# First one-hot table: its load split by columns, its remainder steps reordered

A Trainium2 kernel in raw Bass, reviewed for correctness before it was run.

## The reference

~~~python
import numpy as np
import jax
import jax.numpy as jnp
def _softmax(x, axis=-1):
    return jax.nn.softmax(x, axis=axis)
def _gelu(x):
    return jax.nn.gelu(x, approximate=True)
def _silu(x):
    return jax.nn.silu(x)
def _sigmoid(x):
    return jax.nn.sigmoid(x)
def _layernorm(x, axis=-1, eps=1e-05):
    m = jnp.mean(x, axis=axis, keepdims=True)
    v = jnp.var(x, axis=axis, keepdims=True)
    return (x - m) / jnp.sqrt(v + eps)
def _scatter_add(tgt, idx, src, axis=0):
    return tgt.at[idx].add(src)
def _segment_sum(src, seg, n):
    return jax.ops.segment_sum(src, seg, n)
kernel_name = 'mk_dlrm_tower_d1_rec_r8_e07e4a'
def setup_inputs(seed: int=0):
    np.random.seed(seed)
    _w = jnp.asarray
    def _rec_inputs():
        import jax
        import jax.numpy as jnp
        _tk = jax.random.key(seed)
        dense_ctx = jax.random.normal(jax.random.fold_in(_tk, 190), (512, 16), jnp.float32)
        ids = jnp.stack([jax.random.randint(jax.random.fold_in(_tk, 200 + f), (512,), 0, v, jnp.int32) for f, v in enumerate([1250, 12500, 1250, 1250, 1000, 1000, 1000, 12500, 12500, 125000, 1000, 1250, 12500, 12500, 1000, 1250, 12500, 1250, 1000, 1250, 12500, 12500, 1000, 1000, 1000, 1250, 1250])], axis=1)
        tbl_0 = 0.05 * jax.random.normal(jax.random.fold_in(_tk, 500 + 0), (1250, 128), jnp.float32)
        tbl_1 = 0.05 * jax.random.normal(jax.random.fold_in(_tk, 500 + 1), (12500, 128), jnp.float32)
        tbl_2 = 0.05 * jax.random.normal(jax.random.fold_in(_tk, 500 + 2), (1250, 128), jnp.float32)
        tbl_3 = 0.05 * jax.random.normal(jax.random.fold_in(_tk, 500 + 3), (1250, 128), jnp.float32)
        tbl_4 = 0.05 * jax.random.normal(jax.random.fold_in(_tk, 500 + 4), (1000, 128), jnp.float32)
        tbl_5 = 0.05 * jax.random.normal(jax.random.fold_in(_tk, 500 + 5), (1000, 128), jnp.float32)
        tbl_6 = 0.05 * jax.random.normal(jax.random.fold_in(_tk, 500 + 6), (1000, 128), jnp.float32)
        tbl_7 = 0.05 * jax.random.normal(jax.random.fold_in(_tk, 500 + 7), (12500, 128), jnp.float32)
        tbl_8 = 0.05 * jax.random.normal(jax.random.fold_in(_tk, 500 + 8), (12500, 128), jnp.float32)
        tbl_9 = 0.05 * jax.random.normal(jax.random.fold_in(_tk, 500 + 9), (125000, 128), jnp.float32)
        tbl_10 = 0.05 * jax.random.normal(jax.random.fold_in(_tk, 500 + 10), (1000, 128), jnp.float32)
        tbl_11 = 0.05 * jax.random.normal(jax.random.fold_in(_tk, 500 + 11), (1250, 128), jnp.float32)
        tbl_12 = 0.05 * jax.random.normal(jax.random.fold_in(_tk, 500 + 12), (12500, 128), jnp.float32)
        tbl_13 = 0.05 * jax.random.normal(jax.random.fold_in(_tk, 500 + 13), (12500, 128), jnp.float32)
        tbl_14 = 0.05 * jax.random.normal(jax.random.fold_in(_tk, 500 + 14), (1000, 128), jnp.float32)
        tbl_15 = 0.05 * jax.random.normal(jax.random.fold_in(_tk, 500 + 15), (1250, 128), jnp.float32)
        tbl_16 = 0.05 * jax.random.normal(jax.random.fold_in(_tk, 500 + 16), (12500, 128), jnp.float32)
        tbl_17 = 0.05 * jax.random.normal(jax.random.fold_in(_tk, 500 + 17), (1250, 128), jnp.float32)
        tbl_18 = 0.05 * jax.random.normal(jax.random.fold_in(_tk, 500 + 18), (1000, 128), jnp.float32)
        tbl_19 = 0.05 * jax.random.normal(jax.random.fold_in(_tk, 500 + 19), (1250, 128), jnp.float32)
        tbl_20 = 0.05 * jax.random.normal(jax.random.fold_in(_tk, 500 + 20), (12500, 128), jnp.float32)
        tbl_21 = 0.05 * jax.random.normal(jax.random.fold_in(_tk, 500 + 21), (12500, 128), jnp.float32)
        tbl_22 = 0.05 * jax.random.normal(jax.random.fold_in(_tk, 500 + 22), (1000, 128), jnp.float32)
        tbl_23 = 0.05 * jax.random.normal(jax.random.fold_in(_tk, 500 + 23), (1000, 128), jnp.float32)
        tbl_24 = 0.05 * jax.random.normal(jax.random.fold_in(_tk, 500 + 24), (1000, 128), jnp.float32)
        tbl_25 = 0.05 * jax.random.normal(jax.random.fold_in(_tk, 500 + 25), (1250, 128), jnp.float32)
        tbl_26 = 0.05 * jax.random.normal(jax.random.fold_in(_tk, 500 + 26), (1250, 128), jnp.float32)
        _rk = jax.random.fold_in(_tk, 7)
        W_top1 = 0.0521996 * jax.random.normal(jax.random.fold_in(_tk, 801), (367, 512), jnp.float32)
        W_top2 = 0.0441942 * jax.random.normal(jax.random.fold_in(_tk, 802), (512, 256), jnp.float32)
        W_top3 = 0.0625 * jax.random.normal(jax.random.fold_in(_tk, 803), (256, 1), jnp.float32)
        b_top1 = jnp.zeros((512,), jnp.float32)
        b_top2 = jnp.zeros((256,), jnp.float32)
        return (dense_ctx, ids, tbl_0, tbl_1, tbl_2, tbl_3, tbl_4, tbl_5, tbl_6, tbl_7, tbl_8, tbl_9, tbl_10, tbl_11, tbl_12, tbl_13, tbl_14, tbl_15, tbl_16, tbl_17, tbl_18, tbl_19, tbl_20, tbl_21, tbl_22, tbl_23, tbl_24, tbl_25, tbl_26, W_top1, b_top1, W_top2, b_top2, W_top3)
    dense_ctx, ids, tbl_0, tbl_1, tbl_2, tbl_3, tbl_4, tbl_5, tbl_6, tbl_7, tbl_8, tbl_9, tbl_10, tbl_11, tbl_12, tbl_13, tbl_14, tbl_15, tbl_16, tbl_17, tbl_18, tbl_19, tbl_20, tbl_21, tbl_22, tbl_23, tbl_24, tbl_25, tbl_26, W_top1, b_top1, W_top2, b_top2, W_top3 = _rec_inputs()
    def _L0_rec_setup():
        import jax, jax.numpy as jnp
        import numpy as np
        key = jax.random.key(seed)
        B, F, D = (2048, 27, 128)
        inputs = jax.random.normal(key, (B, F, D), dtype=jnp.float32)
        return {'inputs': inputs, 'num_feas': F}
    _L0_rec_all = _L0_rec_setup()
    _L0_rec_in = {k: v for k, v in _L0_rec_all.items() if k in ()}
    del _L0_rec_all
    return {'dense_ctx': dense_ctx, 'ids': ids, 'tbl_0': tbl_0, 'tbl_1': tbl_1, 'tbl_2': tbl_2, 'tbl_3': tbl_3, 'tbl_4': tbl_4, 'tbl_5': tbl_5, 'tbl_6': tbl_6, 'tbl_7': tbl_7, 'tbl_8': tbl_8, 'tbl_9': tbl_9, 'tbl_10': tbl_10, 'tbl_11': tbl_11, 'tbl_12': tbl_12, 'tbl_13': tbl_13, 'tbl_14': tbl_14, 'tbl_15': tbl_15, 'tbl_16': tbl_16, 'tbl_17': tbl_17, 'tbl_18': tbl_18, 'tbl_19': tbl_19, 'tbl_20': tbl_20, 'tbl_21': tbl_21, 'tbl_22': tbl_22, 'tbl_23': tbl_23, 'tbl_24': tbl_24, 'tbl_25': tbl_25, 'tbl_26': tbl_26, 'W_top1': W_top1, 'b_top1': b_top1, 'W_top2': W_top2, 'b_top2': b_top2, 'W_top3': W_top3}
def reference(dense_ctx, ids, tbl_0, tbl_1, tbl_2, tbl_3, tbl_4, tbl_5, tbl_6, tbl_7, tbl_8, tbl_9, tbl_10, tbl_11, tbl_12, tbl_13, tbl_14, tbl_15, tbl_16, tbl_17, tbl_18, tbl_19, tbl_20, tbl_21, tbl_22, tbl_23, tbl_24, tbl_25, tbl_26, W_top1, b_top1, W_top2, b_top2, W_top3):
    import jax
    import jax.numpy as jnp
    def _L0_rec_ref(inputs, num_feas):
        import jax, jax.numpy as jnp
        import numpy as np
        dot_products = jnp.einsum('bnd,bmd->bnm', inputs, inputs)
        r, c = np.tril_indices(num_feas, k=-1)
        flat_interactions = dot_products[:, c, r]
        return flat_interactions
    e = jnp.stack([tbl_0[ids[:, 0]], tbl_1[ids[:, 1]], tbl_2[ids[:, 2]], tbl_3[ids[:, 3]], tbl_4[ids[:, 4]], tbl_5[ids[:, 5]], tbl_6[ids[:, 6]], tbl_7[ids[:, 7]], tbl_8[ids[:, 8]], tbl_9[ids[:, 9]], tbl_10[ids[:, 10]], tbl_11[ids[:, 11]], tbl_12[ids[:, 12]], tbl_13[ids[:, 13]], tbl_14[ids[:, 14]], tbl_15[ids[:, 15]], tbl_16[ids[:, 16]], tbl_17[ids[:, 17]], tbl_18[ids[:, 18]], tbl_19[ids[:, 19]], tbl_20[ids[:, 20]], tbl_21[ids[:, 21]], tbl_22[ids[:, 22]], tbl_23[ids[:, 23]], tbl_24[ids[:, 24]], tbl_25[ids[:, 25]], tbl_26[ids[:, 26]]], axis=1)
    z = _L0_rec_ref(e, 27)
    z = z.reshape(z.shape[0], -1)
    h = jnp.concatenate([z, dense_ctx], axis=1)
    h = jnp.maximum(h @ W_top1 + b_top1, 0.0)
    h = jnp.maximum(h @ W_top2 + b_top2, 0.0)
    y = h @ W_top3
    return y
_drawn_inputs = setup_inputs
def setup_inputs(seed=0):
    import zlib
    import numpy as np
    out = dict(_drawn_inputs(seed))
    spreads = {'b_top1': (0.0, 0.1), 'b_top2': (0.0, 0.1)}
    factors = {}
    for name, (base, spread) in spreads.items():
        noise = np.random.default_rng([zlib.crc32(name.encode()), seed]).standard_normal(out[name].shape)
        drawn = base * np.exp(spread * noise) if base else spread * noise
        out[name] = jnp.asarray(drawn.astype(out[name].dtype))
    for name, factor in factors.items():
        out[name] = (out[name] * factor).astype(out[name].dtype)
    return out
~~~

## The kernel before

This version passed the check below.

~~~python
import numpy as np
import concourse.bass as bass
from concourse import mybir
from contextlib import ExitStack
B = 512
F = 27
D = 128
ND = 16
H1, H2 = 512, 256
P = 128
T = B // P
SLOT = 32
GS = P // SLOT
GROUPS = P // GS
UNIT = 8
GB = 3
HS = 2
HM = HS * SLOT
HN = HS * F
UNITS = GROUPS // UNIT
BANK = 512
HALF = (F - 1) // 2
MERGED = HALF + 1
TURNED = HALF * SLOT
ROWS = HALF * F + HALF
KC = 3
KL = ROWS - (KC - 1) * P
assert 0 < KL and KL + ND <= P
CR = 125
CA = CR // 16 * 16
ROWS_OH = {4: 1000, 5: 1000, 6: 1000, 10: 1000, 14: 1000, 18: 1000, 22: 1000, 23: 1000, 24: 1000, 0: 1250, 2: 1250,
           3: 1250}
ONEHOT = list(ROWS_OH)
X = len(ONEHOT)
CHS = [r // CR for r in ROWS_OH.values()]
CHM = max(CHS)
KINDS = sorted(set(CHS))
ACT_CS = X * [1]
DVE_CS = [ch - a for ch, a in zip(CHS, ACT_CS)]
NT = 4
LOWS = 4
GATHERED = [f for f in range(F) if f not in ONEHOT]
NG = len(GATHERED)
ORDER = ONEHOT + GATHERED
TRANS = 4
TG = [(a, min(a + TRANS, NG)) for a in range(0, NG, TRANS)]
TG_LAST = TG[:-1] + [(TG[-1][0], NG - 1), (NG - 1, NG)]
def groups_of(t):
    return TG_LAST if t == T - 1 else TG
EB = 3
MC = H1 // P
MC2 = H2 // P
WARM = 4
COPIES = 16
DVE_TAKES = [(2, 3), (3, 1), (3, 2), (3, 4)]
BETWEEN = [0, 0, 1, 1, 0, 1, 0, 1, 1, 0, 1, 1]
EARLY_TR = sum(BETWEEN)
assert len(BETWEEN) == X
def fill_order():
    groups = [("tr", t, g) for t in range(T) for g in range(len(groups_of(t)))]
    order = []
    for n in range(X):
        order.append(("oh", n))
        order += groups[:BETWEEN[n]]
        groups = groups[BETWEEN[n]:]
    return order + groups
def tower(nc, ids, ids_t, dense_t, tbls, w1, w2, cols, pick, y):
    fp32, f32r, i32, i16 = mybir.dt.float32, mybir.dt.float32r, mybir.dt.int32, mybir.dt.int16
    ALU = mybir.AluOpType
    ACT = mybir.ActivationFunctionType
    FILLS = fill_order()
    FILL_NO = {w: i for i, w in enumerate(FILLS)}
    EARLY = FILLS[:X + EARLY_TR]
    def bank(i):
        return i % 4 if i < len(EARLY) else i % 2
    def before(i):
        return next((j for j in range(i - 1, -1, -1) if bank(j) == bank(i)), None)
    def taker(i):
        return "dve" if FILLS[i][1:] in DVE_TAKES else "act"
    def taken_by(eng, i):
        return sum(taker(j) == eng for j in range(i + 1))
    with ExitStack() as ctx:
        def sb(name, shape, dt=fp32):
            return ctx.enter_context(nc.sbuf_tensor(name, shape, dt))
        def pb(name, shape):
            return ctx.enter_context(nc.psum_tensor(name, shape, fp32))
        def sem(name):
            return ctx.enter_context(nc.semaphore(name))
        ids_sb = sb("ids_sb", [P, T, F], i32)
        ids_bc = sb("ids_bc", [P, NT, B], i16)
        table = sb("table", [CR, NT, CHM * D])
        high = sb("high", [CR, 2, CHM * D], f32r)
        low = sb("low", [CR, 2, CHM * D], f32r)
        onehot = sb("onehot", [CR, 2, CHM, B], f32r)
        row_int = sb("row_int", [P, len(KINDS), CHM], i32)
        row_nos = sb("row_nos", [P, len(KINDS), CHM])
        first = sb("first", [1, 1])
        emb = sb("emb", [P, EB, NG, D])
        embT = sb("embT", [P, T, P, SLOT])
        ident = sb("ident", [P, P])
        prod = sb("prod", [P, 2, GROUPS, MERGED])
        pairs = sb("pairs", [P, 2, TURNED])
        pairsT = sb("pairsT", [P, T, KC, P])
        pick_sb = sb("pick_sb", [P, 3, MERGED], i32)
        w1_sb = sb("w1_sb", [P, KC, H1])
        w2_sb = sb("w2_sb", [P, MC, H2])
        cols_sb = sb("cols_sb", [P, MC + 2 * MC2])
        b1_sb = cols_sb[:, 0:MC]
        b2_sb = cols_sb[:, MC:MC + MC2]
        w3_sb = cols_sb[:, MC + MC2:MC + 2 * MC2]
        h1 = sb("h1", [P, MC, P])
        h2 = sb("h2", [P, MC2, P])
        y_sb = sb("y_sb", [1, B])
        fill = pb("fill", [P, 4, BANK])
        gram_banks = [pb(f"gram{i}", [P, BANK]) for i in range(GB)]
        gram = [g[:, 0:UNIT * HN].rearrange("p (g j) -> p g j", j=HN) for g in gram_banks]
        layer = [fill[:, 2 + i, :] for i in range(2)]
        def sums2(t, m2):
            return (gram_banks[m2] if t == T - 1 else layer[m2])[:, 0:P]
        sums3 = pb("sums3", [1, P])[:]
        ids_in = sem("ids_in")
        idsbc_in = [sem(f"idsbc_in{n}") for n in range(X)]
        table_in = [sem(f"table_in{n}") for n in range(X)]
        pick_in = sem("pick_in")
        w_in = sem("w_in")
        gathered = [[sem(f"gathered{t}_{g}") for g in range(len(groups_of(t)))] for t in range(T)]
        row_made = sem("row_made")
        row_ready = sem("row_ready")
        first_done = sem("first_done")
        ident_zero = sem("ident_zero")
        ident_ready = sem("ident_ready")
        zeros_ready = sem("zeros_ready")
        onehot_v = sem("onehot_v")
        distance_ready = sem("distance_ready")
        onehot_a = sem("onehot_a")
        high_ready = sem("high_ready")
        low_ready = sem("low_ready")
        filled = sem("filled")
        taken_v = sem("taken_v")
        taken_a = sem("taken_a")
        gram_ready = sem("gram_ready")
        prod_a = sem("prod_a")
        merged = sem("merged")
        columns_ready = sem("columns_ready")
        pairs_ready = sem("pairs_ready")
        turned = sem("turned")
        pairsT_a = sem("pairsT_a")
        pairsT_v = sem("pairsT_v")
        layer1_ready = sem("layer1_ready")
        h1_a = sem("h1_a")
        h1_v = sem("h1_v")
        layer2_ready = sem("layer2_ready")
        h2_a = sem("h2_a")
        h2_v = sem("h2_v")
        layer3_ready = sem("layer3_ready")
        y_ready = sem("y_ready")
        y_out = sem("y_out")
        block = ctx.enter_context(nc.Block())
        @block.sync
        def _(sp):
            def load_onehot(n):
                f = ONEHOT[n]
                if n >= NT:
                    sp.wait_ge(filled, FILL_NO[("oh", n - NT)] + 1)
                sp.dma_start(ids_bc[:, n % NT, :], ids_t[:, f:f + 1, :].broadcast_to([COPIES, P // COPIES, B])).then_inc(
                    idsbc_in[n], 16)
                rows = tbls[f].rearrange("(p c) d -> p (c d)", c=CHS[n])
                size = CHS[n] * D
                sp.dma_start(table[0:CA, n % NT, 0:size], rows[0:CA]).then_inc(table_in[n], 16)
                sp.dma_start(table[CA:CR, n % NT, 0:size], rows[CA:CR]).then_inc(table_in[n], 16)
            sp.dma_start(ids_sb[:], ids.rearrange("(t p) f -> p t f", p=P)).then_inc(ids_in, 16)
            for n in range(NT):
                load_onehot(n)
            sp.dma_start(pick_sb[:], pick).then_inc(pick_in, 16)
            for n in range(NT, X):
                load_onehot(n)
            sp.dma_start(w1_sb[:], w1).then_inc(w_in, 16)
            sp.dma_start(w2_sb[:], w2.rearrange("(c p) n -> p c n", p=P)).then_inc(w_in, 16)
            sp.dma_start(cols_sb[:], cols).then_inc(w_in, 16)
            sp.dma_start(pairsT[KL:KL + ND, :, KC - 1, :], dense_t.rearrange("n (t b) -> n t b", t=T)).then_inc(w_in, 16)
            sp.wait_ge(y_ready, T)
            sp.dma_start(y, y_sb[:, :]).then_inc(y_out, 16)
            sp.wait_ge(y_out, 16)
        @block.gpsimd
        def _(pool):
            for k, ch in enumerate(KINDS):
                nc.gpsimd.iota(row_int[:, k, :], pattern=[[1, CHM]], base=0, channel_multiplier=ch).then_inc(row_made, 1)
            nc.gpsimd.memset(ident[:], 0.0).then_inc(ident_zero, 1)
            pool.wait_ge(ident_zero, 1)
            nc.gpsimd.affine_select(out=ident[:], in_=ident[:], compare_op=ALU.not_equal, fill=1.0, base=0,
                                    pattern=[[-1, P]], channel_multiplier=1).then_inc(ident_ready, 1)
            pool.wait_ge(ids_in, 16)
            for t in range(T):
                for g, (a, e) in enumerate(groups_of(t)):
                    if t >= EB:
                        last = max(k for k, group in enumerate(groups_of(t - EB)) if group[0] <= a)
                        pool.wait_ge(filled, FILL_NO[("tr", t - EB, last)] + 1)
                    for n in range(a, e):
                        f = GATHERED[n]
                        nc.gpsimd.indirect_dma_start(
                            out=emb[:, t % EB, n, :], out_offset=None, in_=tbls[f],
                            in_offset=bass.IndirectOffsetOnAxis(ap=ids_sb[:, t, f:f + 1], axis=0),
                        ).then_inc(gathered[t][g], 16)
        def row_no(n, c):
            k = KINDS.index(CHS[n])
            return row_nos[0:CR, k, c:c + 1]
        def take_fill(eng, copy, taken, what):
            i = FILL_NO[what]
            eng.wait_ge(filled, i + 1)
            if what[0] == "oh":
                copy(embT[:, :, :, what[1]].rearrange("p t b -> p (t b)"), fill[:, bank(i), :]).then_inc(taken, 1)
            else:
                _, t, g = what
                a, e = groups_of(t)[g]
                copy(embT[:, t, :, X + a:X + e],
                     fill[:, bank(i), 0:(e - a) * P].rearrange("p (n b) -> p b n", b=P)).then_inc(taken, 1)
        @block.vector
        def _(dve):
            def make_onehot(n):
                if n >= 2:
                    dve.wait_ge(filled, FILL_NO[("oh", n - 2)] + 1)
                dve.wait_ge(idsbc_in[n], 16)
                for c in range(DVE_CS[n]):
                    nc.vector.tensor_scalar(onehot[:, n % 2, c, :], ids_bc[0:CR, n % NT, :], row_no(n, c),
                                            None, ALU.is_equal).then_inc(onehot_v, 1)
                    k = c - (DVE_CS[n] - LOWS)
                    if k >= 0:
                        dve.wait_ge(high_ready, 2 * n + 1 + k // (LOWS // 2))
                        size = CHS[n] * D // LOWS
                        a, e = k * size, (k + 1) * size
                        nc.vector.tensor_tensor(low[:, n % 2, a:e], table[:, n % NT, a:e],
                                                high[:, n % 2, a:e].bitcast(fp32), ALU.subtract).then_inc(low_ready, 1)
            def take_transposes(*groups):
                for t, g in groups:
                    if taker(FILL_NO[("tr", t, g)]) == "dve":
                        take_fill(dve, nc.vector.tensor_copy, taken_v, ("tr", t, g))
            def take_products(t, u):
                i = t * UNITS + u
                dve.wait_ge(prod_a, i + 1)
                for k, col in enumerate((HALF, F, F + HALF)):
                    if k > 0:
                        dve.wait_ge(merged, 3 * i + k)
                    nc.vector.copy_predicated(prod[:, t % 2, u * UNIT:(u + 1) * UNIT, :],
                                              pick_sb[:, k, :].unsqueeze(1).broadcast_to([P, UNIT, MERGED]),
                                              gram[i % GB][:, :, col:col + MERGED]).then_inc(merged, 1)
            def turn(t):
                dve.wait_ge(merged, 3 * UNITS * (t + 1))
                if t >= 2:
                    dve.wait_ge(turned, t - 1)
                by_column = prod[:, t % 2, :, :].rearrange("p g c -> p c g")
                nc.vector.transpose(pairs[:, t % 2, :].rearrange("p (i c) -> p c i", c=HALF),
                                    by_column[:, 0:HALF, :]).then_inc(columns_ready, 1)
                dve.wait_ge(columns_ready, t + 1)
                nc.vector.transpose(pairs[:, t % 2, HALF * F:HALF * F + SLOT],
                                    by_column[:, HALF, :]).then_inc(pairs_ready, 1)
            def take_turned(t):
                dve.wait_ge(turned, t + 1)
                nc.vector.tensor_copy(pairsT[0:KL, t, KC - 1, :], layer[1][0:KL, 0:P]).then_inc(pairsT_v, 1)
            def take_layer1(t):
                dve.wait_ge(layer1_ready, 2 * t + 2)
                if t > 0:
                    dve.wait_ge(layer2_ready, 2 * t)
                for m in (2, 3):
                    nc.vector.tensor_scalar(h1[:, m, :], layer[1][:, (m - 2) * P:(m - 1) * P], b1_sb[:, m:m + 1],
                                            0.0, ALU.add, ALU.max).then_inc(h1_v, 1)
            def take_layer2(t):
                dve.wait_ge(layer2_ready, 2 * t + 2)
                if t > 0:
                    dve.wait_ge(layer3_ready, t)
                nc.vector.tensor_scalar(h2[:, 1, :], sums2(t, 1), b2_sb[:, 1:2], 0.0, ALU.add,
                                        ALU.max).then_inc(h2_v, 1)
            def take_layer3(t):
                dve.wait_ge(layer3_ready, t + 1)
                nc.vector.tensor_copy(y_sb[:, t * P:(t + 1) * P].rearrange("o (g s) -> o s g", s=GS),
                                      sums3.rearrange("o (s g) -> o s g", s=GS)).then_inc(y_ready, 1)
            nc.vector.memset(embT[:, :, :, F:SLOT].rearrange("p t b s -> p (t b) s"), 0.0).then_inc(zeros_ready, 1)
            dve.wait_ge(row_made, len(KINDS))
            nc.vector.tensor_copy(row_nos[:], row_int[:]).then_inc(row_ready, 1)
            dve.wait_ge(row_ready, 1)
            for n in range(X):
                make_onehot(n)
            dve.wait_ge(pick_in, 16)
            dve.wait_ge(zeros_ready, 1)
            take_transposes((1, 3))
            for u in range(UNITS):
                take_products(0, u)
            turn(0)
            take_transposes((2, 0))
            for u in range(2):
                take_products(1, u)
            take_transposes((2, 1))
            take_products(1, 2)
            take_turned(0)
            take_products(1, 3)
            take_transposes((2, 2))
            turn(1)
            dve.wait_ge(w_in, 64)
            take_layer1(0)
            take_transposes((2, 3))
            take_layer2(0)
            take_products(2, 0)
            take_turned(1)
            for u in range(1, 4):
                take_products(2, u)
            take_layer1(1)
            turn(2)
            take_layer2(1)
            take_layer3(0)
            take_transposes((3, 0))
            take_turned(2)
            take_transposes((3, 1))
            take_transposes((3, 2))
            take_layer1(2)
            take_transposes((3, 3))
            take_transposes((3, 4))
            for u in range(UNITS):
                take_products(3, u)
            turn(3)
            take_layer2(2)
            take_layer3(1)
            take_turned(3)
            take_layer3(2)
            take_layer1(3)
            take_layer2(3)
            take_layer3(3)
        @block.scalar
        def _(act):
            def take_transposes(*groups):
                for t, g in groups:
                    if taker(FILL_NO[("tr", t, g)]) == "act":
                        take_fill(act, nc.scalar.copy, taken_a, ("tr", t, g))
            def take_products(t, u):
                i = t * UNITS + u
                act.wait_ge(gram_ready, i + 1)
                if t >= 2 and u == 0:
                    act.wait_ge(pairs_ready, t - 1)
                nc.scalar.copy(prod[:, t % 2, u * UNIT:(u + 1) * UNIT, :],
                               gram[i % GB][:, :, 0:MERGED]).then_inc(prod_a, 1)
            def take_turned(t):
                act.wait_ge(turned, t + 1)
                nc.scalar.copy(pairsT[:, t, 0:2, :],
                               layer[0][:, 0:2 * P].rearrange("p (k b) -> p k b", k=2)).then_inc(pairsT_a, 1)
            def take_layer1(t):
                act.wait_ge(layer1_ready, 2 * t + 1)
                if t > 0:
                    act.wait_ge(layer2_ready, 2 * t)
                for m in (0, 1):
                    nc.scalar.activation(h1[:, m, :], layer[0][:, m * P:(m + 1) * P], ACT.Relu,
                                         bias=b1_sb[:, m:m + 1]).then_inc(h1_a, 1)
            def take_layer2(t):
                act.wait_ge(layer2_ready, 2 * t + 1)
                if t > 0:
                    act.wait_ge(layer3_ready, t)
                nc.scalar.activation(h2[:, 0, :], sums2(t, 0), ACT.Relu, bias=b2_sb[:, 0:1]).then_inc(h2_a, 1)
            def onehot_chunk(n):
                if n >= 2:
                    act.wait_ge(filled, FILL_NO[("oh", n - 2)] + 1)
                act.wait_ge(idsbc_in[n], 16)
                for c in range(DVE_CS[n], CHS[n]):
                    nc.scalar.activation(onehot[:, n % 2, c, :], ids_bc[0:CR, n % NT, :], ACT.Abs, bias=row_no(n, c),
                                         scale=-1.0).then_inc(distance_ready, 1)
                for c in range(DVE_CS[n], CHS[n]):
                    act.wait_ge(distance_ready, sum(ACT_CS[:n]) + c - DVE_CS[n] + 1)
                    chunk = onehot[:, n % 2, c, :]
                    nc.scalar.activation(chunk, chunk.bitcast(fp32), ACT.Relu, bias=1.0,
                                         scale=-1.0).then_inc(onehot_a, 1)
            def round_table(n):
                act.wait_ge(table_in[n], 32)
                if n >= 2:
                    act.wait_ge(filled, FILL_NO[("oh", n - 2)] + 1)
                half = CHS[n] * D // 2
                for a in (0, half):
                    nc.scalar.copy(high[:, n % 2, a:a + half], table[:, n % NT, a:a + half]).then_inc(high_ready, 1)
            act.wait_ge(row_ready, 1)
            nc.scalar.activation(first[:], row_nos[0:1, 0, 0:1], ACT.Abs).then_inc(first_done, 1)
            onehot_chunk(0)
            round_table(0)
            onehot_chunk(1)
            round_table(1)
            act.wait_ge(zeros_ready, 1)
            for what in EARLY:
                take_fill(act, nc.scalar.copy, taken_a, what)
                if what[0] == "oh" and what[1] + 2 < X:
                    round_table(what[1] + 2)
                    onehot_chunk(what[1] + 2)
            take_transposes((1, 3))
            for u in range(UNITS):
                take_products(0, u)
            take_transposes((2, 0))
            for u in range(2):
                take_products(1, u)
            take_transposes((2, 1))
            take_products(1, 2)
            take_turned(0)
            take_products(1, 3)
            take_transposes((2, 2))
            act.wait_ge(w_in, 64)
            take_layer1(0)
            take_transposes((2, 3))
            take_layer2(0)
            take_products(2, 0)
            take_turned(1)
            for u in range(1, 4):
                take_products(2, u)
            take_layer1(1)
            take_layer2(1)
            take_transposes((3, 0))
            take_turned(2)
            take_transposes((3, 1))
            take_transposes((3, 2))
            take_layer1(2)
            take_transposes((3, 3))
            take_transposes((3, 4))
            for u in range(UNITS):
                take_products(3, u)
            take_layer2(2)
            take_turned(3)
            take_layer1(3)
            take_layer2(3)
        @block.tensor
        def _(pe):
            def bank_free(i):
                j = before(i)
                if j is not None:
                    pe.wait_ge(taken_v if taker(j) == "dve" else taken_a, taken_by(taker(j), j))
            def one_hot(n):
                i = FILL_NO[("oh", n)]
                bank_free(i)
                ch = CHS[n]
                for c in range(ch):
                    if c % (ch // 2) == 0:
                        pe.wait_ge(high_ready, 2 * n + 1 + c // (ch // 2))
                    if c >= DVE_CS[n]:
                        pe.wait_ge(onehot_a, sum(ACT_CS[:n]) + c - DVE_CS[n] + 1)
                    else:
                        pe.wait_ge(onehot_v, sum(DVE_CS[:n]) + c + 1)
                    nc.tensor.matmul(fill[:, bank(i), :], high[:, n % 2, c * D:(c + 1) * D], onehot[:, n % 2, c, :],
                                     start=(c == 0), stop=False)
                pe.wait_ge(low_ready, LOWS * (n + 1))
                for c in range(ch):
                    last = nc.tensor.matmul(fill[:, bank(i), :], low[:, n % 2, c * D:(c + 1) * D],
                                            onehot[:, n % 2, c, :], start=False, stop=(c == ch - 1))
                last.then_inc(filled, 1)
            def transposes(t, g):
                i = FILL_NO[("tr", t, g)]
                bank_free(i)
                a, e = groups_of(t)[g]
                pe.wait_ge(gathered[t][g], 16 * (e - a))
                for n in range(a, e):
                    last = nc.tensor.transpose(fill[:, bank(i), (n - a) * P:(n - a + 1) * P], emb[:, t % EB, n, :],
                                               ident[:])
                last.then_inc(filled, 1)
            def products(t, u):
                i = t * UNITS + u
                if u == 0:
                    last_fill = max(FILL_NO[("tr", t, len(groups_of(t)) - 1)], FILL_NO[("oh", X - 1)])
                    pe.wait_ge(taken_a, taken_by("act", last_fill))
                    if taken_by("dve", last_fill) > 0:
                        pe.wait_ge(taken_v, taken_by("dve", last_fill))
                if i >= GB:
                    pe.wait_ge(merged, 3 * (i - GB + 1))
                for g in range(UNIT):
                    for h in range(GS // HS):
                        b = (u * UNIT + g) * GS + HS * h
                        pair = embT[:, t, b:b + HS, :]
                        last = nc.tensor.matmul(gram[i % GB][HM * h:HM * (h + 1), g, :],
                                                pair.rearrange("p b s -> p (b s)"), pair[:, :, 0:F],
                                                start=True, stop=True)
                last.then_inc(gram_ready, 1)
            def turn(t):
                pe.wait_ge(pairs_ready, t + 1)
                if t == 0:
                    pe.wait_ge(taken_a, len(EARLY))
                else:
                    pe.wait_ge(h2_a, t)
                    pe.wait_ge(h2_v, t)
                for k in range(KC):
                    rows = KL if k == KC - 1 else P
                    last = nc.tensor.transpose(layer[k // 2][0:rows, k % 2 * P:(k % 2 + 1) * P],
                                               pairs[:, t % 2, k * P:k * P + rows], ident[:])
                last.then_inc(turned, 1)
            def layer1(t, ms):
                pe.wait_ge(pairsT_a, t + 1)
                pe.wait_ge(pairsT_v, t + 1)
                for m in ms:
                    for k in range(KC):
                        rows = KL + ND if k == KC - 1 else P
                        last = nc.tensor.matmul(layer[m // 2][:, m % 2 * P:(m % 2 + 1) * P],
                                                w1_sb[0:rows, k, m * P:(m + 1) * P], pairsT[0:rows, t, k, :],
                                                start=(k == 0), stop=(k == KC - 1))
                last.then_inc(layer1_ready, 1)
            def layer2(t):
                if t == T - 1:
                    for m in range(MC):
                        pe.wait_ge(h1_a if m < 2 else h1_v, 2 * t + m % 2 + 1)
                        for m2 in range(MC2):
                            last = nc.tensor.matmul(sums2(t, m2), w2_sb[:, m, m2 * P:(m2 + 1) * P], h1[:, m, :],
                                                    start=(m == 0), stop=(m == MC - 1))
                            if m == MC - 1:
                                last.then_inc(layer2_ready, 1)
                    return
                for m2 in range(MC2):
                    if m2 == 1:
                        pe.wait_ge(h1_v, 2 * t + 2)
                    for m in range(MC):
                        pe.wait_ge(h1_a if m < 2 else h1_v, 2 * t + (2 if m2 == 0 and m < 2 else m % 2 + 1))
                        last = nc.tensor.matmul(sums2(t, m2), w2_sb[:, m, m2 * P:(m2 + 1) * P], h1[:, m, :],
                                                start=(m == 0), stop=(m == MC - 1))
                    last.then_inc(layer2_ready, 1)
            def layer3(t):
                pe.wait_ge(h2_v, t + 1)
                pe.wait_ge(h2_a, t + 1)
                if t > 0:
                    pe.wait_ge(y_ready, t)
                for m2 in range(MC2):
                    last = nc.tensor.matmul(sums3, w3_sb[:, m2:m2 + 1], h2[:, m2, :],
                                            start=(m2 == 0), stop=(m2 == MC2 - 1))
                last.then_inc(layer3_ready, 1)
            def keep_busy(b, count):
                for _ in range(count):
                    nc.tensor.matmul(fill[:, b, :].rearrange("p (r c) -> p r c", r=4), ident[:],
                                     ident[:].unsqueeze(1).broadcast_to([P, 4, P]), start=True, stop=True)
            pe.wait_ge(ident_ready, 1)
            keep_busy(3, WARM)
            for what in EARLY:
                if what[0] == "oh":
                    one_hot(what[1])
                else:
                    transposes(what[1], what[2])
            pe.wait_ge(zeros_ready, 1)
            transposes(1, 3)
            for u in range(UNITS):
                products(0, u)
            transposes(2, 0)
            for u in range(2):
                products(1, u)
            transposes(2, 1)
            products(1, 2)
            turn(0)
            products(1, 3)
            transposes(2, 2)
            pe.wait_ge(w_in, 64)
            layer1(0, (0, 1))
            layer1(0, (2, 3))
            transposes(2, 3)
            layer2(0)
            products(2, 0)
            turn(1)
            for u in range(1, 4):
                products(2, u)
            layer1(1, (0, 1))
            layer1(1, (2, 3))
            layer2(1)
            layer3(0)
            transposes(3, 0)
            turn(2)
            transposes(3, 1)
            transposes(3, 2)
            layer1(2, (0, 1))
            layer1(2, (2, 3))
            transposes(3, 3)
            transposes(3, 4)
            for u in range(UNITS):
                products(3, u)
            layer2(2)
            layer3(1)
            turn(3)
            layer3(2)
            layer1(3, (0, 1))
            layer1(3, (2, 3))
            layer2(3)
            layer3(3)
def kernel(**inputs):
    import concourse.bacc as bacc
    from concourse.bass_utils import run_bass_kernel_spmd as run
    nc = bacc.Bacc("TRN2", target_bir_lowering=False, num_devices=1)
    arrays = {}
    def give(name, a):
        a = np.ascontiguousarray(a)
        arrays[name] = a
        return nc.dram_tensor(name, a.shape, mybir.dt.from_np(a.dtype), kind="ExternalInput").ap()
    w_top1 = np.asarray(inputs["W_top1"])
    w1 = np.zeros((KC * P, H1), w_top1.dtype)
    pick = np.zeros((GS, SLOT, 3, MERGED), np.int32)
    pick[1::HS, :, 1] = 1
    for j in range(F):
        c = j if j < HALF else j - HALF
        for i in ((j + r) % F for r in range(1, HALF + 1)):
            hi, lo = max(ORDER[i], ORDER[j]), min(ORDER[i], ORDER[j])
            w1[HALF * F + i if c == HALF else HALF * i + c] = w_top1[hi * (hi - 1) // 2 + lo]
            pick[0::HS, i, 0, c] = j >= HALF
            pick[1::HS, i, 2, c] = j >= HALF
    w1[ROWS:ROWS + ND] = w_top1[F * (F - 1) // 2:]
    w1 = w1.reshape(KC, P, H1).transpose(1, 0, 2)
    ids = give("ids_dram", inputs["ids"])
    halves = np.ascontiguousarray(np.asarray(inputs["ids"]).T).view(np.int16).reshape(F, B, 2)
    ids_t = give("ids_t_dram", np.tile(halves[:, :, 0], (COPIES, 1, 1)))
    dense = np.asarray(inputs["dense_ctx"]).T.reshape(ND, T, GROUPS, GS).transpose(0, 1, 3, 2)
    dense_t = give("dense_t_dram", dense.reshape(ND, B))
    tbls = [give(f"tbl_{f}_dram", inputs[f"tbl_{f}"]) for f in range(F)]
    w1 = give("w1_dram", w1)
    w2 = give("w2_dram", inputs["W_top2"])
    columns = [np.asarray(inputs[n]).reshape(-1, P) for n in ("b_top1", "b_top2", "W_top3")]
    cols = give("cols_dram", np.concatenate(columns).T)
    pick = give("pick_dram", pick.reshape(P, 3, MERGED))
    y = nc.dram_tensor("y_dram", (B, 1), mybir.dt.float32, kind="ExternalOutput").ap()
    tower(nc, ids, ids_t, dense_t, tbls, w1, w2, cols, pick, y.rearrange("b o -> o b"))
    r = run(nc, [arrays], core_ids=[0])
    return r.results[0]["y_dram"]
~~~

## The change

The first one-hot feature has nothing earlier to hide its table load behind, so the load is cut into two column halves. ScalarE can then round the first half into `high` while the second half is still arriving. For that feature VectorE also builds all its one-hot chunks before it computes the four `low` remainders, so the chunks do not wait for the table. All other features keep their old schedule.

~~~diff
--- before.py
+++ after.py
@@ -165,10 +165,12 @@
                 sp.dma_start(ids_bc[:, n % NT, :], ids_t[:, f:f + 1, :].broadcast_to([COPIES, P // COPIES, B])).then_inc(
                     idsbc_in[n], 16)
                 rows = tbls[f].rearrange("(p c) d -> p (c d)", c=CHS[n])
                 size = CHS[n] * D
-                sp.dma_start(table[0:CA, n % NT, 0:size], rows[0:CA]).then_inc(table_in[n], 16)
-                sp.dma_start(table[CA:CR, n % NT, 0:size], rows[CA:CR]).then_inc(table_in[n], 16)
+                step = size // 2 if n == 0 else size
+                for a in range(0, size, step):
+                    sp.dma_start(table[0:CA, n % NT, a:a + step], rows[0:CA, a:a + step]).then_inc(table_in[n], 16)
+                    sp.dma_start(table[CA:CR, n % NT, a:a + step], rows[CA:CR, a:a + step]).then_inc(table_in[n], 16)
             sp.dma_start(ids_sb[:], ids.rearrange("(t p) f -> p t f", p=P)).then_inc(ids_in, 16)
             for n in range(NT):
                 load_onehot(n)
             sp.dma_start(pick_sb[:], pick).then_inc(pick_in, 16)
@@ -222,15 +224,19 @@
                 dve.wait_ge(idsbc_in[n], 16)
                 for c in range(DVE_CS[n]):
                     nc.vector.tensor_scalar(onehot[:, n % 2, c, :], ids_bc[0:CR, n % NT, :], row_no(n, c),
                                             None, ALU.is_equal).then_inc(onehot_v, 1)
-                    k = c - (DVE_CS[n] - LOWS)
-                    if k >= 0:
-                        dve.wait_ge(high_ready, 2 * n + 1 + k // (LOWS // 2))
-                        size = CHS[n] * D // LOWS
-                        a, e = k * size, (k + 1) * size
-                        nc.vector.tensor_tensor(low[:, n % 2, a:e], table[:, n % NT, a:e],
-                                                high[:, n % 2, a:e].bitcast(fp32), ALU.subtract).then_inc(low_ready, 1)
+                    if n > 0 and c >= DVE_CS[n] - LOWS:
+                        low_piece(n, c - (DVE_CS[n] - LOWS))
+                if n == 0:
+                    for k in range(LOWS):
+                        low_piece(n, k)
+            def low_piece(n, k):
+                dve.wait_ge(high_ready, 2 * n + 1 + k // (LOWS // 2))
+                size = CHS[n] * D // LOWS
+                a, e = k * size, (k + 1) * size
+                nc.vector.tensor_tensor(low[:, n % 2, a:e], table[:, n % NT, a:e],
+                                        high[:, n % 2, a:e].bitcast(fp32), ALU.subtract).then_inc(low_ready, 1)
             def take_transposes(*groups):
                 for t, g in groups:
                     if taker(FILL_NO[("tr", t, g)]) == "dve":
                         take_fill(dve, nc.vector.tensor_copy, taken_v, ("tr", t, g))
@@ -369,8 +375,10 @@
                 if n >= 2:
                     act.wait_ge(filled, FILL_NO[("oh", n - 2)] + 1)
                 half = CHS[n] * D // 2
                 for a in (0, half):
+                    if n == 0 and a > 0:
+                        act.wait_ge(table_in[n], 64)
                     nc.scalar.copy(high[:, n % 2, a:a + half], table[:, n % NT, a:a + half]).then_inc(high_ready, 1)
             act.wait_ge(row_ready, 1)
             nc.scalar.activation(first[:], row_nos[0:1, 0, 0:1], ACT.Abs).then_inc(first_done, 1)
             onehot_chunk(0)
~~~

## The check

The check is the build for the chip, then a run in the instruction-level simulator with its race detector on. The run must end, and the outputs must be finite and agree with the reference within bounds. The ways it can end:

A. it passes
B. a data race: two accesses to the same memory (SBUF, PSUM or DRAM) that nothing orders, a PSUM bank conflict among them
C. a semaphore race: a wait that different increments can meet, or an increment or clear that is not ordered with a wait and can change what the wait sees
D. deadlock or hang: instructions wait on each other for ever, whether the build finds the cycle, the simulator stops, or the run times out
E. NaN or inf turns up in an output or on the way
F. wrong values: finite, but they differ from the reference by more than the check allows
G. a read of memory that was never written or still holds another tile's data, or an access out of bounds
H. the build refuses the kernel: no space, an operand or instruction that the hardware rules do not allow, or a check of the builder such as low-precision accumulation
I. the chip stops the program with an error

## The review, before the run

**Sizes.** `CHS[0]` is 1000/125 = 8, so `size` is 1024 and `step` is 512. The loop runs for `a` = 0 and 512 and issues four DMAs on `table_in[0]`: rows 0:112 and 112:125 of the first half, then the same rows of the second half. Together they add 64. For n > 0 `step == size`, so there are two DMAs and 32, as before. The four destinations are disjoint, cover `table[0:125, 0, 0:1024]`, and match their source slices.

**The wait for the first half (least trusted).** `round_table(0)` still begins with `act.wait_ge(table_in[n], 32)`. Before the change 32 was the total of the semaphore, so passing meant everything had landed. Now the total is 64.

SP issues all four DMAs back to back, with no wait between them. Any increments that sum to 32 pass the wait. The intended ones are the two first-half DMAs. A first-half DMA with a second-half DMA also reaches 32, and so do partial counts from all four.

Issue from one queue does not fix completion order. The Trainium skill's page "DMA: Bandwidth & Descriptors" says that completion is not FIFO per issuing engine. It also says that two in-flight DMAs sharing a semaphore can satisfy a wait early.

The shapes make this concrete. By that page's rule, a 112-partition DMA uses 16 engines. A 13-partition DMA uses 13, and the sequencer posts the other 3 at once. The two 13-row DMAs therefore give 6 before any data lands. The remaining 26 can include increments from both of the second half's DMAs.

After the wait, ScalarE copies `table[:, 0, 0:512]` into `high`. Nothing else orders that read against the first-half DMAs. VectorE's `low_piece(0, 0)` and `low_piece(0, 1)` read the same columns behind `high_ready` >= 1, so they inherit the gap.

Elsewhere every wait on a DMA semaphore is for its full total: `ids_in` 16, `idsbc_in[n]` 16, `table_in[n]` 32 for n > 0, `pick_in` 16, `w_in` 64, `y_out` 16, and `gathered` 16 per feature gathered. This is the only wait on a partial sum. A race detector that asks which increments can meet a wait has a case here. If the simulator retires DMAs in order, the values would still be right.

**The second half.** `act.wait_ge(table_in[n], 64)` is the full total, so the copy of columns 512:1024 is ordered. `low_piece(0, 2)` and `low_piece(0, 3)` wait for `high_ready` >= 2 and are safe.

**VectorE order and counts.** For n = 0 the 7 one-hot chunks come first, then 4 pieces, so `onehot_v` gains 7 and `low_ready` gains 4 as before. PE's `low_ready` >= `LOWS * (n + 1)` and its `onehot_v` sums still fit. For n > 0, c >= `DVE_CS[n] - LOWS` gives k = 0..3 as before. `low_piece` is defined after `make_onehot` but before the first call.

**Deadlock.** `low_piece(0, k)` waits for ScalarE. ScalarE needs `row_ready`, which VectorE signals earlier, plus `idsbc_in[0]` and the table. None of these waits on `low`. SP's reload for n = 4 waits for the first fill, which needs only loads already issued. No cycle.

**Reuse.** `table` slot 0 is rewritten at n = 4 after `filled` covers feature 0. `high`, `low` and `onehot` slots are reused at n = 2 behind the same semaphore. PSUM banks are untouched.

**Numerics and operands.** Values, dtypes and the high/low split are unchanged. `half` = 512 is chunks 0 to 3, which matches PE's `high_ready` wait at c = 4. Both inputs of the subtraction start at partition 0.

Chances: A 14%, B 10%, C 71%, D 1%, E 1%, F 1%, G 1%, H 1%, I 0%.

Forecast: C

## The result

The version failed with a semaphore race.

~~~text
SemaphoreRace: Activation (I-692) waits for semaphore $113 table_in0 >= 32, which can be met by SP (I-54) (incremented it to 16), SP (I-55) (incremented it to 32) and also by SP (I-56) (incremented it to 48), SP (I-57) (incremented it to 64): on hardware the wait may pass after either.
~~~

## The repair

A later version passed the same check. Against the failing version:

~~~diff
--- before.py
+++ after.py
@@ -121,6 +121,7 @@
         ids_in = sem("ids_in")
         idsbc_in = [sem(f"idsbc_in{n}") for n in range(X)]
         table_in = [sem(f"table_in{n}") for n in range(X)]
+        half_in = sem("half_in")
         pick_in = sem("pick_in")
         w_in = sem("w_in")
         gathered = [[sem(f"gathered{t}_{g}") for g in range(len(groups_of(t)))] for t in range(T)]
@@ -168,8 +169,9 @@
                 size = CHS[n] * D
                 step = size // 2 if n == 0 else size
                 for a in range(0, size, step):
-                    sp.dma_start(table[0:CA, n % NT, a:a + step], rows[0:CA, a:a + step]).then_inc(table_in[n], 16)
-                    sp.dma_start(table[CA:CR, n % NT, a:a + step], rows[CA:CR, a:a + step]).then_inc(table_in[n], 16)
+                    landed = table_in[n] if a == 0 else half_in
+                    sp.dma_start(table[0:CA, n % NT, a:a + step], rows[0:CA, a:a + step]).then_inc(landed, 16)
+                    sp.dma_start(table[CA:CR, n % NT, a:a + step], rows[CA:CR, a:a + step]).then_inc(landed, 16)
             sp.dma_start(ids_sb[:], ids.rearrange("(t p) f -> p t f", p=P)).then_inc(ids_in, 16)
             for n in range(NT):
                 load_onehot(n)
@@ -377,7 +379,7 @@
                 half = CHS[n] * D // 2
                 for a in (0, half):
                     if n == 0 and a > 0:
-                        act.wait_ge(table_in[n], 64)
+                        act.wait_ge(half_in, 32)
                     nc.scalar.copy(high[:, n % 2, a:a + half], table[:, n % NT, a:a + half]).then_inc(high_ready, 1)
             act.wait_ge(row_ready, 1)
             nc.scalar.activation(first[:], row_nos[0:1, 0, 0:1], ACT.Abs).then_inc(first_done, 1)
~~~

## Which parts matter

Each of these was run through the same check:

- only the part of the repair at lines 124 to 124 (from `pick_in = sem("pick_in")`) of the failing version: failed with a semaphore race, as before
- the repair without its part at lines 171 to 172 (from `sp.dma_start(table[0:CA, n % NT, a:a + step], rows[0:CA, a:a + step]).`) of the failing version: failed with a semaphore race, as before
- the repair without its part at lines 380 to 380 (from `act.wait_ge(table_in[n], 64)`) of the failing version: deadlocked ("DeadlockException: Deadlock detected! / simulate(): machine quiescent with 22 timeline(s) still parked — deadlock: /   core 0 I-254: parked on SemWait { wait: SyncWait { sync_type: semaphore, id: 156, ant_name: Some("filled"), wait_mode: sem_ge_imm, wait_value: Some(4), wait_reg: None }, receive_overhead_ns: 8 }")

## Why

**The fault.** In `load_onehot(0)` the new loop `for a in range(0, size, step):` has `size` = 1024 and `step` = 512, so it makes two trips. Each trip issues two DMAs with `.then_inc(table_in[n], 16)`. The semaphore therefore receives four increments, for a total of 64. Before the change it received two, for a total of 32.

`round_table(0)` kept `act.wait_ge(table_in[n], 32)` in front of the first copy into `high`. While 32 was the total, the wait could pass only when both DMAs had landed. With a total of 64 it is a partial sum.

SP issues the four DMAs with no wait among them, so any of their increments that sum to 32 can meet the wait. The tool message names the second pair as well as the first. In the checker's count I-54 and I-55 bring `table_in0` to 16 and 32, and I-56 and I-57 bring it to 48 and 64. By code order the first two are the column half at `a` = 0 and the last two the half at `a` = 512. The wait may pass on a mix of increments from both halves while the first half is still arriving. The copy of columns 0 to 511 has no other order against its loads.

The later `act.wait_ge(table_in[n], 64)` is a full total, but it comes after the first copy and cannot protect it.

**The repair.** The lines that remove the race are `landed = table_in[n] if a == 0 else half_in` and the two `.then_inc(landed, 16)`. `table_in[0]` now gets only the first half's two increments, so 32 is again its total. `half_in` gets only the second half's two.

The repair without its part at lines 171 to 172 failed with the same semaphore race, and the declaration `half_in = sem("half_in")` alone did too. The declaration is needed only so that the name exists.

The changed wait, `act.wait_ge(half_in, 32)`, must go with the split. Without it the run deadlocked rather than raced:

- In code order ScalarE passes the first wait in `round_table(0)`, makes the first copy, and then stands at `table_in[0]` >= 64. That semaphore now stops at 32.
- PE's first fill, `one_hot(0)`, needs `high_ready` >= 2 at chunk 4, which the second copy would give. PE never increments `filled`.
- The printed wait, `filled` >= 4, needs the fill numbered 3. The fills run one-hot 0, 1, 2 and then the transposes of ("tr", 0, 0). Two places in the code wait for that value: ScalarE's `take_fill`, which ScalarE has not reached, and GpSimd before its first group of `t` = 3. I-254 is therefore most likely GpSimd's wait, far downstream of the cause.

This is a cure and does more than quiet the checker: each wait now asks for the full total of a semaphore that only its own half's DMAs increment.

**What has nothing to do with it.** The move of the remainder step into `low_piece`, and building all chunks of feature 0 first, stayed unchanged in the version that passed.

**What is not settled.** The message reports the ambiguous wait, and no run shows stale data in `high` or wrong outputs. Waiting for 64 before both copies should also remove the ambiguity, at the cost of the overlap; not run.

## On a chip

Yes, it could: ScalarE could round table columns that had not landed, and the embeddings of the first one-hot feature could come out wrong with no error. This rests on the Trainium skill's "DMA: Bandwidth & Descriptors", which says that DMAs need not complete in issue order and reports stale data on trn2 when two in-flight DMAs share a semaphore. No chip run of this kernel is shown.

## The review in hindsight

The review was right. The deciding step was to recount the semaphore after the loop doubled its DMAs: "Before the change 32 was the total of the semaphore, so passing meant everything had landed. Now the total is 64." It then named the second half's two DMAs as sources of increments that can help to reach 32; the tool lists the same two.

It also closed the neighbouring waits by their totals and found the 64 wait safe. It kept the letter C apart from wrong values by noting that in-order retirement in the simulator would leave the values right. The engine-count arithmetic (3 increments posted at once by each 13-row DMA) was not needed for the verdict, but it follows from the cited rule.

## What to carry to other kernels

When a change splits one DMA into several, recount the total of its completion semaphore and compare every existing wait with it. A wait below the total of DMAs in flight together does not say which of them landed, even if they were issued in order from one engine. Give each part that is waited for separately its own semaphore. Move the matching wait in the same edit: here, splitting the increments without moving the wait deadlocked.
